# A change to a kernel

A Trainium2 kernel in raw Bass. Each change is traced through the code before it is run; then its result is given, and at the end why.

## The inputs

The reference program's inputs, by name, type and shape:

~~~text
x: float32 [16, 56, 128]
ctx_1024: float32 [16, 1500, 128]
mask_Bx1xSxS2_if1: int32 [16, 1, 56, 1500]
g_xattn: float32 [2]
g_ffn: float32 [2]
L0_xattn_Wv: float32 [8, 8]
L0_xattn_Wk: float32 [8, 8]
L0_xattn_Wq: float32 [8, 8]
L0_xattn_Wo: float32 [128, 128]
L0_xattn_bo: float32 [128]
L0_ffn_gate_w: float32 [128, 8]
L0_ffn_sh_gate: float32 [128, 256]
L0_ffn_sh_up: float32 [128, 256]
L0_ffn_sh_down: float32 [256, 128]
L0_ffn_rt_gate: float32 [8, 128, 256]
L0_ffn_rt_up: float32 [8, 128, 256]
L0_ffn_rt_down: float32 [8, 256, 128]
L1_xattn_Wq: float32 [1024, 128]
L1_xattn_bq: float32 [1024]
L1_xattn_Wkv: float32 [2048, 128]
L1_xattn_bkv: float32 [2048]
L1_xattn_Wo: float32 [128, 1024]
L1_xattn_bo: float32 [128]
L1_ffn_w_gate: float32 [512, 128]
L1_ffn_w_up: float32 [512, 128]
L1_ffn_w_down: float32 [128, 512]
~~~

## The kernel

This version passes the check below. Parts that the changes do not touch are left out, as marked.

~~~python
import concourse.bass as bass
from concourse import mybir
from contextlib import ExitStack
import struct
F32 = mybir.dt.float32
F16 = mybir.dt.float16
BF16 = mybir.dt.bfloat16
I32 = mybir.dt.int32
ALU = mybir.AluOpType
ACT = mybir.ActivationFunctionType
AX = mybir.AxisListType
def wait(engine, semaphore, value):
    if not isinstance(value, int) or value > 0:
        engine.wait_ge(semaphore, value)
def flamingo_kernel(nc, x, ctx_in, mask, g_xattn, g_ffn,
                    wv0, wk0, wq0, wo0, bo0, gate_w, sh_gate, sh_up, sh_down, rt_gate, rt_up, rt_down,
                    wq1, bq1, wkv1, bkv1, wo1, bo1, w_gate, w_up, w_down, out):
    B, S, E = x.shape
    S2 = ctx_in.shape[1]
    H = 16
    D0 = E // H
    D1 = wq1.shape[0] // H
    KC = 12
    KP = S2 // KC
    ROWS = H * S
    NTOK = B * S
    TT = NTOK // 128
    HALF = NTOK // 2
    G = 4
    HG = H // G
    GC = HG * S
    T0 = 8
    R0 = 2 * S
    HALF_ROWS = ROWS // 2
# ... lines 35 to 38 left out
    T1 = ROWS // 128
    UC = KC // 2
    NE = gate_w.shape[1]
# ... lines 42 to 44 left out
    JC = INNER1 // 128
# ... lines 46 to 48 left out
    SCALE1 = float(D1) ** -0.5
    PSCALE = 2.0 ** 14
    W_SCALE = 2.0 ** 8
    ROUND = 1.5 * 2.0 ** 23
    LAST = B // 2 - 1
    EARLY = (B - 2) * S // 128
    ctx = ExitStack()
    with ctx:
        def sb(name, shape, dt=F32):
            return ctx.enter_context(nc.sbuf_tensor(name, shape, dt))
        sems = {}
        def sem(name):
            if name not in sems:
                sems[name] = ctx.enter_context(nc.semaphore(name))
            return sems[name]
        ident = sb("ident", [128, 128])
        ident16 = sb("ident16", [128, 128], F16)
        ones_f = sb("ones_f", [128, 128])
# ... lines 67 to 73 stand in the diff
        expert_row = sb("expert_row", [NE, NE, 128], F16)
# ... lines 75 to 100 left out
        wg_sb = sb("wg_sb", [128, 3, JC, 128])
# ... lines 102 to 111 left out
        h_deq = sb("h_deq", [128, TT])
# ... lines 113 to 119 stand in the diff
        REGION = 35072
        region = sb("region", [128, REGION])
        at = [0]
        def carve(shape, dt=F32):
            size = 1
            for n in shape[1:]:
                size *= n
            words = size if dt in (F32, I32) else (size + 1) // 2
            t = region[0:shape[0], at[0]:at[0] + words]
            at[0] += words
            assert at[0] <= REGION, at[0]
            if dt is not F32:
                t = t.bitcast(dt)
            if len(shape) > 2:
# ... lines 134 to 140 stand in the diff
        out0_w = carve([128, 4, 128])
        c_sum = [carve([KP, 8, 32]) for _ in range(2)]
        any_row = [carve([KP, S]) for _ in range(2)]
        u_raw = [carve([128, R0]) for _ in range(2)]
# ... lines 145 to 157 stand in the diff
        c_pv = [carve([KP, KC, 8, 32]) for _ in range(2)]
        sum_6 = carve([KP, 6, E])
        spread_w = carve([128, 4, 32])
        at[0] = before_p0
# ... lines 162 to 168 left out
        at[0] = 0
        wo1_sb = carve([128, 8, 128])
        wq1_sb = carve([128, 8, 128])
        wk1_sb = carve([128, 8, 128])
        wv1_sb = carve([128, 8, 128])
        wo1_t = carve([128, 8, 128])
# ... lines 175 to 180 left out
        at[0] = 0
        q1 = carve([128, 2, B, ROWS], F16)
# ... lines 183 to 197 stand in the diff
        xs_split = carve([128, 2, NTOK], F16)
# ... lines 199 to 203 left out
        act_split = [carve([128, 2, 512], F16) for _ in range(3)]
# ... lines 205 to 210 stand in the diff
        xq = carve([128, TT, E], BF16)
# ... lines 212 to 214 left out
        silu1 = carve([128, 2, INNER1])
# ... lines 216 to 221 stand in the diff
            t = pair(u).rearrange("p a b -> p (a b)")
            return t if dt is F32 else t.bitcast(dt)
# ... lines 224 to 234 stand in the diff
        def ring0(*what):
            return pair(RING0.index(what))
        def wait_ring0(pe, b, par, *what):
            k, at_b, at_par = RING0.index(what) - 2, b, par
            while True:
# ... lines 240 to 261 left out
                else:
                    pe.wait_ge(sem("neg_row0"), at_b * 2 + (n + 2))
# ... lines 264 to 301 stand in the diff
            engine.sem_inc(sem(f"passed_{name}"), 1)
        def batches(engine, body):
            body(0, 0, True, False)
            body(1, 1, False, False)
            with engine.Fori(1, LAST) as i:
                body(i * 2, 0, False, False)
                body(i * 2 + 1, 1, False, False)
            body(B - 2, 0, False, False)
            body(B - 1, 1, False, True)
# ... lines 311 to 317 left out
        FFN_HALVES = [(0, 512), (512, NTOK)]
# ... lines 319 to 325 stand in the diff
        assert EARLY == TT - 1
# ... lines 327 to 334 left out
                wait_apart(sp, "sp", (sem("low0"), b - 1))
                wait_apart(sp, "sp", (sem("c_sum0"), b - 1))
            else:
                wait_apart(sp, "sp", (sem("split_done1"), b - 1))
# ... lines 339 to 341 left out
            wait_apart(sp, "sp", (sem("mask_done"), b))
            for two in range(2):
                sp.dma_start(mask_in[two * S:(two + 1) * S, :], mask[b, 0]).then_inc(sem("mask_in"), 16)
        def sync_stack(sp, b, par):
            wait_apart(sp, "sp", (sem("st0"), (b - 1) * (2 * NP)))
            for g in range(G):
                if g % 2 == 0:
                    wait_apart(sp, "sp", (sem(f"ct_done0_{g // 2}"), b + 1))
                rows = 64 * (g % 2)
                sp.dma_start(c_stack[par][0:64, g], c_t0[rows:rows + 64, g // 2]).then_inc(sem(f"stack{par}_{g}"), 16)
                sp.dma_start(c_stack[par][64:96, g], c_t0[rows:rows + 32, g // 2]).then_inc(sem(f"stack{par}_{g}"), 16)
        def sync_keep(sp, b, par):
# ... lines 354 to 359 stand in the diff
            for n, w in enumerate((wq0, wk0, wv0)):
                sp.dma_start(w8[:, n, :], w.unsqueeze(0).broadcast_to((H, D0, D0))).then_inc(sem("in_w8"), 16)
# ... lines 362 to 390 left out
            sync_keep(sp, 0, 0)
# ... lines 392 to 398 stand in the diff
                sp.dma_start(out.rearrange("b s e -> (b s) e")[128 * t:128 * (t + 1), :], x_tok[:, t, :])\
                    .then_inc(sem("stored"), 16)
            sp.wait_ge(sem("stored"), 16 * TT)
        def pool_rstd(pool, number, tiles_before, tiles):
            a, z = tiles
            pool.wait_ge(sem("ln_var"), tiles_before + z - a)
# ... lines 405 to 413 stand in the diff
            for m in (bq1_pad, ident, ident16, ident_b, expert_row, spread_w, row_of):
# ... lines 415 to 421 left out
                                   pattern=[[-1, 128]], channel_multiplier=1).then_inc(sem("const"), 1)
            pool.affine_select(out=head_of[:], in_=head_of[:], compare_op=ALU.is_ge, fill=0.0, base=0,
                               pattern=[[-D0, H]], channel_multiplier=1).then_inc(sem("const"), 1)
            pool.affine_select(out=place[:], in_=place[:], compare_op=ALU.is_ge, fill=0.0, base=0,
                               pattern=[[-D0, HG], [1, 32]], channel_multiplier=0).then_inc(sem("const"), 1)
            pool.affine_select(out=spread_w[:], in_=spread_w[:], compare_op=ALU.not_equal, fill=1.0, base=0,
                               pattern=[[-32, 4], [0, 32]], channel_multiplier=1).then_inc(sem("const"), 1)
            pool.affine_select(out=row_of[:], in_=row_of[:], compare_op=ALU.not_equal, fill=1.0, base=0,
                               pattern=[[0, H // 2], [-1, S]], channel_multiplier=1).then_inc(sem("const"), 1)
            pool.wait_ge(sem("const"), 7)
            pool.affine_select(out=head_of[:], in_=head_of[:], compare_op=ALU.is_ge, fill=0.0, base=D0 - 1,
                               pattern=[[D0, H]], channel_multiplier=-1).then_inc(sem("const"), 1)
            pool.affine_select(out=place[:], in_=place[:], compare_op=ALU.is_ge, fill=0.0, base=D0 - 1,
                               pattern=[[D0, HG], [-1, 32]], channel_multiplier=0).then_inc(sem("const"), 1)
            pool.affine_select(out=expert_row[:], in_=expert_row[:], compare_op=ALU.not_equal, fill=1.0, base=0,
                               pattern=[[-1, NE], [0, 128]], channel_multiplier=1).then_inc(sem("const"), 1)
            pool_rstd(pool, 0, 0, (0, TT))
# ... lines 439 to 445 stand in the diff
                high, low = c_split0[0:KP, :, :, 0, :], c_split0[0:KP, :, :, 1, :]
# ... lines 447 to 519 left out
            for r in range(2 * NE):
                if r == NE + 6:
# ... lines 522 to 528 stand in the diff
            pe.wait_ge(sem("ln_norm"), TT * (layer + 1))
            wait(pe, sem("const"), 1)
# ... lines 531 to 533 left out
        def pe_block_turn(pe, ready, tiles, where, name="block_ready"):
# ... lines 535 to 537 left out
        def pe_norm_half(pe, tiles):
            pe.wait_ge(sem("ln_norm"), TT * 2 + tiles[-1] + 1)
            for t in tiles:
                pe.transpose(in_bank_7(t), x_norm[:, t, :], ident[:]).then_inc(sem("ln_turned"), 1)
        def pe_rows0(pe, b, par, t):
            if t % 2 == 0:
# ... lines 544 to 550 stand in the diff
# ... lines 551 to 558 left out
        def pe_st0(pe, b, par, h, i):
            wait_ring0(pe, b, par, "s", h, i)
            if i == 0:
                pe.wait_ge(sem("neg_row0"), b * 2 + (h + 1))
# ... lines 563 to 574 stand in the diff
            if i == 0:
                wait(pe, sem("u_raw0"), b * 2 + h)
# ... lines 577 to 599 left out
        def pe_prep0(pe, b, n, place):
            pe.wait_ge(sem("low0"), b + 1)
            if isinstance(b, int) and b == 0 and n == 0:
                pe.wait_ge(sem("const"), 3)
            into = place.rearrange("p a b -> p (a b)").bitcast(F16)
            for c in range(KC):
# ... lines 606 to 638 stand in the diff
                last = pe.matmul(projected1().rearrange("p (b s) -> p b s", b=2),
                                 out1_w[:, h, :], u1[:, :, S * h:S * (h + 1)], start=(h == 0), stop=(h == H - 1))
# ... lines 641 to 670 stand in the diff
        def _(pe):
# ... lines 672 to 679 left out
            for n in range(2 * H):
# ... lines 681 to 693 left out
                if n == 20:
                    pe.wait_ge(sem("w0_out_sb"), 1)
# ... lines 696 to 701 stand in the diff
            pe_neg0(pe, 0, 0, 0, pair(0))
# ... lines 703 to 747 left out
            def heads4(two, k, n, lhs, rhs, name):
                rows = slice(64 * two, 64 * two + 64)
                for j in range(4):
                    last = pe.matmul(bank[:, n, 128 * j:128 * (j + 1)], lhs[rows, 4 * k + j, :], rhs[rows, 4 * k + j, :],
# ... lines 752 to 765 stand in the diff
            for t in range(TT):
# ... lines 767 to 774 stand in the diff
# ... lines 775 to 868 left out
            def layer1(b, par, first, last):
                for t in range(T1):
                    if t < T1 - 1:
# ... lines 872 to 895 stand in the diff
# ... lines 896 to 910 left out
                    pe.wait_ge(sem("residual"), 3 * TT)
# ... lines 912 to 916 left out
# ... lines 917 to 923 stand in the diff
# ... lines 924 to 951 left out
        def act_block1(act, b):
            act.wait_ge(sem("projected1"), b)
            act.activation(block_t[:, bass.ds((b - 2) * S, 2 * S)], projected1(),
# ... lines 955 to 971 stand in the diff
            if grp == 0 and par == 0:
                wait(act, sem("projected1"), b)
            act.activation(u1[:, par, 128 * a:128 * z], bank[:, U_BANK, 0:128 * (z - a)], ACT.Copy, scale=1.0 / PSCALE)\
# ... lines 975 to 983 stand in the diff
                for g in (2 * n, 2 * n + 1):
# ... lines 985 to 996 stand in the diff
# ... lines 997 to 1052 left out
            for n in range(2):
                act.copy(wo1_t[:, 4 * n:4 * n + 4, :].rearrange("p a b -> p (a b)"), bank[:, 3 + n, :]).then_inc(sem("w1_t"), 1)
            def heads_out(dst, two, k, n, name, scale):
# ... lines 1056 to 1068 stand in the diff
            act.wait_ge(sem("in_down0"), 32)
# ... lines 1070 to 1132 left out
            for n in range(2 * H):
# ... lines 1134 to 1137 left out
                act.activation(q1[:, 0, 8 * half:8 * half + 8, S * h:S * (h + 1)],
                               bank[:, n % 4, 0:HALF].rearrange("p (b s) -> p b s", s=S), ACT.Identity,
                               bias=q_bias[:, h:h + 1]).then_inc(sem("q1_high"), 1)
                if n == 1:
                    block_out(1)
# ... lines 1143 to 1167 stand in the diff
# ... lines 1168 to 1182 left out
                    act.wait_ge(sem("block_done1"), B)
# ... lines 1184 to 1192 left out
                    dve.wait_ge(sem("residual"), TT * (layer - 1) + t + 1)
# ... lines 1194 to 1206 left out
                                         ALU.mult, ALU.add).then_inc(sem("residual"), 1)
# ... lines 1208 to 1233 left out
        def dve_context(dve, layer, halves):
            for n in halves:
                dve.wait_ge(sem(f"ct_turned{layer}"), n + 1)
# ... lines 1237 to 1268 stand in the diff
            dve.wait_ge(sem("const"), 10)
# ... lines 1270 to 1417 left out
            for n in range(2 * H):
# ... lines 1419 to 1421 left out
                dve.scalar_tensor_tensor(q1[:, 1][part], bank[:, n % 4, 0:HALF].rearrange("p (b s) -> p b s", s=S),
                                         q_bias[:, h:h + 1], q1[:, 0][part], ALU.add, ALU.subtract).then_inc(sem("q1_low"), 1)
                if n == 4:
                    dve_residual(dve, 2 * TT, 2, range(4, TT), in_bank_7)
# ... lines 1426 to 1451 stand in the diff
                done = 9 * call
# ... lines 1453 to 1476 left out
            for t in range(TT):
# ... lines 1478 to 1486 left out
                dve.scalar_tensor_tensor(a, bank[:, 2 * (t % 2) + 1, :], x_deq[:, t, 1:2], silu1[:, t % 2, :],
# ... lines 1488 to 1504 stand in the diff
# ... lines 1505 to 1524 left out
~~~

## The check

Each version is built for the chip and then run in the instruction-level simulator with its race detector on. The run must end, and the outputs must be finite and agree with the reference within bounds. A version can fail by a data race, a semaphore race, a deadlock, NaN or inf, wrong values, a read of memory that it has not written, or a refusal by the build. The simulator fills memory that was never written with NaN and refuses most reads of bytes that still belong to an earlier tile.

## Change 1, to the kernel above

~~~diff
--- before.py
+++ after.py
@@ -67,7 +67,7 @@
         half_neg = sb("half_neg", [128, TT])
         head_of = sb("head_of", [128, H])
         place = sb("place", [128, HG, 32])
-        row_of = sb("row_of", [S, H // 2, S], BF16)
+        row_of = sb("row_of", [R0, H // 2, S], BF16)
         negc = sb("negc", [R0, 4], F16)
         none_valid = sb("none_valid", [S, 1], F16)
         expert_id = sb("expert_id", [128, NE])
@@ -113,7 +113,6 @@
         c_in = [sb(f"c_in{p}", [KP, KC, E]) for p in range(2)]
         e_row = [sb(f"e_row{p}", [128, S2]) for p in range(2)]
         neg_max = sb("neg_max", [128, T0])
-        bank_max = sb("bank_max", [128, T1, 3])
         row_sum = sb("row_sum", [128, T0])
         row_inv = sb("row_inv", [128, T0])
         masked = e_row[0][0:R0, :]
@@ -134,7 +133,8 @@
                 dims = [f"d{n}" for n in range(len(shape) - 1)]
                 t = t.rearrange(f"p ({' '.join(dims)}) -> p {' '.join(dims)}", **dict(zip(dims, shape[1:])))
             return t
-        q0 = carve([97, B, ROWS], F16)
+        q0_flat = carve([97, B * ROWS + 128 - R0], F16)
+        q0 = q0_flat[:, 0:B * ROWS].rearrange("q (b r) -> q b r", b=B)
         c_stack = [carve([97, G, KC, 128], F16) for _ in range(2)]
         hole_at = at[0]
         u0 = carve([128, 2, 2, R0])
@@ -145,13 +145,14 @@
         inv_b = carve([128, R0])
         sum_3 = carve([KP, 3, E])
         sum_1 = carve([KP, E])
-        split_at = hole_at + KC * G * 64
+        split_at = B * ROWS + H * 128
         assert at[0] <= split_at
         at[0] = split_at
         c_split0 = carve([128, KC, G, 2, 32], F16)
         c_t0 = carve([128, 2, KC, 128], F16)
         mask_in = carve([R0, S2], I32)
-        mask_bias = [carve([R0, KC, KP], BF16) for _ in range(2)]
+        mask_flat = [carve([R0, S2 + 4], BF16) for _ in range(2)]
+        mask_bias = [m[:, 0:S2].rearrange("q (c k) -> q c k", c=KC) for m in mask_flat]
         before_p0 = at[0]
         p0 = carve([KP, KC, HALF_ROWS])
         after_p0 = at[0]
@@ -183,15 +184,14 @@
         out1_w = carve([128, H, 128])
         assert queries_dead <= (B - 3) * ROWS // 2 and scores_dead <= hole_at
         assert at[0] == split_at
-        c_split1 = carve([128, KC, 2, E], F16)
-        c_keep1 = [carve([128, KC, 2, E], F16)[0:KP],
+        c_split1 = carve([128, 2, KC, E], F16)
+        c_keep1 = [carve([128, 2, KC, E], F16)[0:KP],
                    g_w[:].rearrange("p e i -> p (e i)")[0:KP, 0:KC * E].bitcast(F16)
-                   .rearrange("p (c n e) -> p c n e", c=KC, n=2)]
+                   .rearrange("p (n c e) -> p n c e", c=KC, n=2)]
         c_t1 = [carve([128, 2, KC, 128], F16) for _ in range(2)]
         GROUPS1 = [(0, 4), (4, T1)]
         before_p1 = at[0]
-        p_high1 = [carve([KP, KC, 128 * (b - a)], F16) for a, b in GROUPS1]
-        p_low1 = [carve([KP, KC, 128 * (b - a)], F16) for a, b in GROUPS1]
+        p1 = [carve([128, 2, KC, 128 * (b - a)], F16) for a, b in GROUPS1]
         u1 = carve([128, 2, ROWS])
         at[0] = before_p1
         a1_w = carve([128, H, 128])
@@ -205,6 +205,9 @@
         g_flat, u_flat = (w[:].rearrange("p e i -> p (e i)") for w in (g_w, u_w))
         words = 3 * JC * 128
         w_round = g_flat[:, 0:words].rearrange("p (n j h) -> p n j h", n=3, j=JC)
+        tern_words = words // 2
+        halves1 = [t.bitcast(F16).rearrange("p (n c k) -> p n c k", n=2, c=KC)
+                   for t in (u_flat[:, tern_words:tern_words + KC * 128], wg_sb[:].rearrange("p n j h -> p (n j h)"))]
         w_tern, w_tern_t = (t.bitcast(BF16).rearrange("p (n j h) -> p n j h", n=3, j=JC)
                             for t in (g_flat[:, words:words + words // 2], u_flat[:, 0:words // 2]))
         at[0] = 0
@@ -216,6 +219,10 @@
         act1 = carve([128, 2, INNER1])
         bank = ctx.enter_context(nc.psum_tensor("bank", [128, 8, 512], F32))
         U_BANK = 7
+        T_BANK = 6
+        def score_banks1(par, t):
+            first = 3 * ((t + par) % 2)
+            return bank[:, first:first + 3, 0:4 * KP]
         def pair(u):
             return bank[:, 3 + 2 * (u % 2):5 + 2 * (u % 2), :]
         def pair_flat(u, dt=F32):
@@ -224,11 +231,6 @@
         def pair_chunks(u, cols):
             return pair_flat(u)[0:KP, 0:UC * 128].rearrange("p (c n) -> p c n", n=128)[:, :, 0:cols]
         block = ctx.enter_context(nc.Block())
-        turns = [[("turn", t, 0), ("turn", t, 1)] for t in range(T1)]
-        PROJ, NONE, PREP_0, PREP_1 = ("proj", 0, 0), ("none", 0, 0), ("prep", 0, 0), ("prep", 1, 0)
-        PROJ_AT, PREP_AT = 3, {1: (3, 4)}
-        UNITS = {(1, par): sum(turns[:4], []) + [PREP_0] + turns[4] + [PREP_1] + sum(turns[5:], [])
-                 for par in range(2)}
         RING0 = [("s", 0, 0), ("prep", 0), ("s", 0, 1), ("spread", 0), ("s", 0, 2), ("prep", 1), ("s", 0, 3), ("s", 0, 4),
                  ("s", 0, 5), ("neg", 0), ("s", 1, 0), ("s", 1, 1), ("spread", 1), ("s", 1, 2), ("s", 1, 3), ("s", 1, 4),
                  ("s", 1, 5), ("neg", 1)]
@@ -264,38 +266,6 @@
                     if n == 1:
                         pe.wait_ge(sem("any_row0"), at_b + 2)
                 return
-        def unit_no(layer, par, what):
-            return UNITS[layer, par].index(what)
-        def consumed(layer, b, what):
-            kind, n, u = what
-            if kind == "turn":
-                return sem(f"low_done{layer}"), b * (2 * T1) + 2 * n + u + 1
-            if isinstance(b, int) and b == B - 1:
-                return sem("residual"), 2 * TT + EARLY
-            return sem(f"ct_done{layer}_{n}"), b + 2
-        def wait_pair(engine, layer, b, par, what):
-            units = UNITS[layer, par]
-            k, back = units.index(what) - 2, 0
-            while True:
-                if k < 0:
-                    back, par = back + 1, 1 - par
-                    units = UNITS[layer, par]
-                    k += len(units)
-                before = units[k]
-                fixed = isinstance(b, int)
-                if fixed and b - back < 0:
-                    n = k - (len(units) - 2)
-                    if n in (0, 1):
-                        wait(engine, sem(f"ct_done{layer}_{n}"), 1)
-                    return
-                absent = fixed and (b - back == B or (before[0] == "proj" and b - back == 0)
-                                    or (before[0] == "prep" and b - back == B - 1 and (layer, before) != (1, PREP_0)))
-                if absent or before[0] == "none":
-                    k -= 2
-                    continue
-                s, v = consumed(layer, b - back, before)
-                wait(engine, s, v)
-                return
         def wait_apart(engine, name, *waits):
             for semaphore, count in waits:
                 wait(engine, semaphore, count)
@@ -319,7 +289,7 @@
         def in_banks_56(t):
             return bank[:, 5 + t // 4, 128 * (t % 4):128 * (t % 4 + 1)]
         def early_turned(t):
-            return pair_flat(unit_no(1, 1, PREP_0))[:, 128 * t:128 * (t + 1)]
+            return bank[:, U_BANK if t < 4 else T_BANK, 128 * (t % 4):128 * (t % 4 + 1)]
         def late_turned(t):
             return bank[:, 7, 128:256]
         LATE_AT = 3
@@ -354,6 +324,22 @@
             wait_apart(sp, "sp", (sem("split_done1"), b + 1))
             wait_apart(sp, "sp", (sem("pv_done1"), 2 * (b - 1)))
             sp.dma_start(c_keep1[par], c_split1[0:KP]).then_inc(sem("kept1"), 16)
+        def turned1(b, par, t):
+            return sem(f"turned1_{(t + par) % 2}"), 56 * (b - par) + 16 * ((T1 * par + t) // 2 + 1)
+        def sync_turn1(sp, b, par, t):
+            grp = 0 if t < GROUPS1[1][0] else 1
+            first = GROUPS1[grp][0]
+            if t == first:
+                wait_apart(sp, "sp", (sem("pv_done1"), 2 * (b - 1) + grp + 1))
+            wait_apart(sp, "sp", (sem("low_done1"), b * T1 + t + 1))
+            sp.dma_start_transpose(p1[grp][:, 1, :, 128 * (t - first):128 * (t - first + 1)],
+                                   halves1[(t + par) % 2][:, 1].rearrange("p c k -> p (c k)"))\
+                .then_inc(turned1(b, par, t)[0], 16)
+        def sync_turn_context1(sp, b, par):
+            wait_apart(sp, "sp", (sem("split_done1"), b + 1))
+            wait_apart(sp, "sp", (sem("scores1"), (b - 1) * T1))
+            sp.dma_start_transpose(c_t1[par].rearrange("p n c k -> p (n c) k"), c_split1.rearrange("p n c e -> p (n c e)"))\
+                .then_inc(sem("c_turned1"), 16)
         @block.sync
         def _(sp):
             load(sp, "in_x", [(x_tok[:], x.rearrange("b s e -> (b s) e").rearrange("(t p) e -> p t e", p=128))])
@@ -392,7 +378,12 @@
             def layer1(b, par, first, last):
                 if not last:
                     sync_load_context(sp, 1, b + 1, 1 - par)
-                    sync_keep(sp, b + 1, 1 - par)
+                for t in range(T1):
+                    sync_turn1(sp, b, par, t)
+                    if t == 2 and not last:
+                        sync_turn_context1(sp, b + 1, 1 - par)
+                    if t == GROUPS1[1][0] and not last:
+                        sync_keep(sp, b + 1, 1 - par)
             batches(sp, layer1)
             for t in range(TT):
                 sp.wait_ge(sem("final"), t + 1)
@@ -405,9 +396,13 @@
             pool.tensor_scalar(rstd[:, a:z], mean_var[:, a:z, 1], EPS, None, ALU.add).then_inc(sem("ln_eps"), 1)
             pool.wait_ge(sem("ln_eps"), number + 1)
             pool.tensor_tensor(rstd[:, a:z], rstd[:, a:z], half_neg[:, a:z], ALU.pow).then_inc(sem("ln_rstd"), 1)
+        def pool_high1(pool, b, par, t):
+            wait_apart(pool, "pool", (sem("inv_done1"), 2 * (b * T1 + t) + 2), (sem("turned_high1"), 2 * (b * T1 + t - 1)))
+            pool.tensor_scalar(halves1[(t + par) % 2][:, 0, :, 0:KP], e_row[(t + par) % 2][:].rearrange("p (c k) -> p c k", c=KC),
+                               row_inv[:, t:t + 1], None, ALU.mult).then_inc(sem("high_done1"), 1)
         def pool_context1(pool, b, par):
             pool.wait_ge(sem("high1"), b + 1)
-            pool.tensor_tensor(c_split1[0:KP, :, 1, :], c_in[par][:], c_split1[0:KP, :, 0, :], ALU.subtract)\
+            pool.tensor_tensor(c_split1[0:KP, 1], c_in[par][:], c_split1[0:KP, 0], ALU.subtract)\
                 .then_inc(sem("split_done1"), 1)
         @block.gpsimd
         def _(pool):
@@ -439,7 +434,9 @@
             pool.memset(c_split0[:], 0.0).then_inc(sem("pad0"), 1)
             for e in range(NE):
                 pool.memset(expert_id[:, e:e + 1], float(e - NE)).then_inc(sem("const"), 1)
-            pool.wait_ge(sem("pad0"), 1)
+            for p in range(2):
+                pool.memset(mask_flat[p][:, S2:S2 + 4], 0.0).then_inc(sem("pad0"), 1)
+            pool.wait_ge(sem("pad0"), 3)
             def split0(b, par):
                 wait_apart(pool, "pool", (sem(f"ctx_in0_{par}"), per_use(b, par, 16)), (sem("ct_turned0"), 2 * b))
                 source = c_in[par][:].rearrange("p c (g d) -> p c g d", g=G)
@@ -522,7 +519,12 @@
                     pool_rstd(pool, 2, 2 * TT, (0, 4))
                 expert_tokens(r)
             pool_rstd(pool, 3, 2 * TT + 4, (4, TT))
-            batches(pool, lambda b, par, first, last: None if last else pool_context1(pool, b + 1, 1 - par))
+            def layer1(b, par, first, last):
+                for t in range(T1):
+                    pool_high1(pool, b, par, t)
+                    if t == 2 and not last:
+                        pool_context1(pool, b + 1, 1 - par)
+            batches(pool, layer1)
             pool_rstd(pool, 4, 3 * TT, (0, EARLY))
             pool_rstd(pool, 5, 3 * TT + EARLY, (EARLY, TT))
         def pe_norm_t(pe, layer):
@@ -544,7 +546,7 @@
                 pe.wait_ge(sem(f"stack{par}_{t // 2}"), per_use(b, par, 32))
             wait(pe, sem("max_done0"), b * T0 + t)
             for k in range(3):
-                last = pe.matmul(bank[0:R0, k, 0:4 * KP], q0[0:96, b, R0 * t:R0 * (t + 1)],
+                last = pe.matmul(bank[:, k, 0:4 * KP], q0_flat[0:96, bass.ds(b * ROWS + R0 * t, 128)],
                                  c_stack[par][0:96, t // 2, 4 * k:4 * k + 4, 0:KP], start=True, stop=True)
             last.then_inc(sem("scores0"), 1)
         def pe_neg0(pe, b, par, h, place):
@@ -563,12 +565,12 @@
                 pe.wait_ge(sem("mask_done"), b + 1)
             for n in range(2):
                 c = 2 * i + n
-                into = ring0("s", h, i)[0:KP, n, :]
-                pe.matmul(into[:, 0:HALF_ROWS], mask_bias[par][0:S, c, :], row_of[:].rearrange("p h s -> p (h s)"),
+                into = ring0("s", h, i)[:, n, :]
+                pe.matmul(into[:, 0:HALF_ROWS], mask_flat[par][:, KP * c:KP * c + 128], row_of[:].rearrange("p h s -> p (h s)"),
                           start=True, stop=False)
                 for g in range(2):
                     rows = HALF_ROWS * h + GC * g
-                    last = pe.matmul(into[:, GC * g:GC * (g + 1)], c_stack[par][0:97, 2 * h + g, c, 0:KP],
+                    last = pe.matmul(into[:, GC * g:GC * (g + 1)], c_stack[par][0:97, 2 * h + g, c, :],
                                      q0[0:97, b, rows:rows + GC], start=False, stop=(g == 1))
             last.then_inc(sem("st0"), 1)
         def pe_pv0(pe, b, par, h, i):
@@ -606,33 +608,28 @@
                 last = pe.transpose(into[:, 128 * c:128 * (c + 1)],
                                     c_split0[:, c, 2 * n:2 * n + 2].rearrange("p g two d -> p (g two d)"), ident16[:])
             last.then_inc(sem("ct_turned0"), 1)
-        def pe_turn(pe, layer, b, par, t, parts=(0, 1)):
-            if 0 in parts:
-                pe.wait_ge(sem("norm_done1"), b * T1 + t + 1)
-            for u in parts:
-                wait_pair(pe, layer, b, par, ("turn", t, u))
-                n = unit_no(layer, par, ("turn", t, u))
-                for c in range(UC):
-                    k = UC * u + c
-                    last = pe.transpose(pair(n)[0:KP, c // 4, 128 * (c % 4):128 * (c % 4 + 1)],
-                                        e_row[(t + par) % 2][:, KP * k:KP * (k + 1)], ident[:])
-                last.then_inc(sem(f"turned{layer}"), 1)
-        def pe_prep(pe, layer, b, par, halves):
-            for n in halves:
-                if isinstance(b, int) and b == 0:
-                    if n == 0:
-                        wait(pe, sem("const"), 3)
-                else:
-                    wait_pair(pe, layer, b - 1, 1 - par, ("prep", n, 0))
-                pe.wait_ge(sem("split_done1" if n else "high1"), b + 1)
-                no = unit_no(layer, 1 - par, ("prep", n, 0)) if not (isinstance(b, int) and b == 0) else \
-                    n
+        def pe_prep(pe):
+            for n in range(2):
+                pe.wait_ge(sem("split_done1" if n else "high1"), 1)
                 for c in range(KC):
-                    src = c_split1[:, c, n, :]
-                    last = pe.transpose(pair_flat(no, F16)[:, 128 * c:128 * (c + 1)], src, ident16[:])
-                last.then_inc(sem(f"ct_turned{layer}"), 1)
+                    last = pe.transpose(pair_flat(n, F16)[:, 128 * c:128 * (c + 1)], c_split1[:, n, c, :], ident16[:])
+                last.then_inc(sem("ct_turned1"), 1)
         def projected1():
-            return bank[:, U_BANK, 0:2 * S]
+            return bank[:, T_BANK, 0:2 * S]
+        def turned_half1():
+            return bank[:, T_BANK, :].bitcast(F16)[:, 0:UC * 128]
+        def pe_turn1(pe, b, par, t, u, after_proj=False):
+            if u == 0:
+                pe.wait_ge(sem("high_done1"), b * T1 + t + 1)
+            wait(pe, sem("high_copied1"), 2 * (b * T1 + t) + u)
+            if after_proj:
+                pe.wait_ge(sem("block_done1"), b)
+            if isinstance(b, int) and (b, t, u) == (B - 1, 1, 0):
+                pe.wait_ge(sem("residual"), 2 * TT + EARLY)
+            for c in range(UC):
+                last = pe.transpose(turned_half1()[:, 128 * c:128 * (c + 1)], halves1[(t + par) % 2][:, 0, UC * u + c, :],
+                                    ident16[:])
+            last.then_inc(sem("turned_high1"), 1)
         def pe_proj1(pe, b):
             pe.wait_ge(sem("u_done1"), b * 2)
             for h in range(H):
@@ -641,30 +638,32 @@
             last.then_inc(sem("projected1"), 2)
         def pe_scores1(pe, b, par, t):
             if t == 0:
-                for n in range(2):
-                    pe.wait_ge(sem(f"ct_done1_{n}"), b + 1)
-            wait(pe, sem("exp_done1"), b * T1 + t)
+                if isinstance(b, int) and b == 0:
+                    for n in range(2):
+                        pe.wait_ge(sem(f"ct_done1_{n}"), 1)
+                else:
+                    pe.wait_ge(sem("c_turned1"), b * 16)
+            wait(pe, sem("exp_done1"), b * T1 + t - 1)
             for k in range(3):
                 for ql, cl in ((0, 0), (0, 1), (1, 0)):
-                    last = pe.matmul(bank[:, k, 0:4 * KP], q1[:, ql, b, 128 * t:128 * (t + 1)],
+                    last = pe.matmul(score_banks1(par, t)[:, k, :], q1[:, ql, b, 128 * t:128 * (t + 1)],
                                      c_t1[par][:, cl, 4 * k:4 * k + 4, 0:KP],
                                      start=(ql == 0 and cl == 0), stop=(ql == 1))
-                last.then_inc(sem("scores1"), 1)
+            last.then_inc(sem("scores1"), 1)
         def pe_pv1(pe, b, par, grp, first, end):
             a, z = GROUPS1[grp]
             cols = 128 * (z - a)
             if first == 0:
-                pe.wait_ge(sem("low_done1"), b * (2 * T1) + 2 * z)
-                wait(pe, sem("u_done1"), b * 2 + grp)
-                if grp == 0 and par == 0:
-                    wait(pe, sem("block_done1"), b)
-            if first == 0 and grp == 0:
-                pe.wait_ge(sem("kept1"), (b + 1) * 16)
+                for t in (z - 2, z - 1):
+                    pe.wait_ge(*turned1(b, par, t))
+                pe.wait_ge(sem("high_copied1"), 2 * (b * T1 + z))
+                wait(pe, sem("u_done1"), 2 * b + grp)
+                if grp == 0:
+                    pe.wait_ge(sem("kept1"), (b + 1) * 16)
             for c in range(first, end):
-                for cl, p in ((0, p_high1), (0, p_low1), (1, p_high1)):
-                    last = pe.matmul(bank[:, U_BANK, 0:cols], c_keep1[par][:, c, cl, :], p[grp][:, c, :],
-                                     start=(c == 0 and cl == 0 and p is p_high1),
-                                     stop=(c == KC - 1 and cl == 1))
+                for cl, pl in ((0, 0), (0, 1), (1, 0)):
+                    last = pe.matmul(bank[:, U_BANK, 0:cols], c_keep1[par][:, cl, c, :], p1[grp][0:KP, pl, c, :],
+                                     start=(c == 0 and cl + pl == 0), stop=(c == KC - 1 and cl == 1))
             if end == KC:
                 last.then_inc(sem("pv_done1"), 1)
         @block.tensor
@@ -696,6 +695,7 @@
                     for k in range(2):
                         pe_prep0(pe, 0, k, pair(k))
             pe.wait_ge(sem("q0_low"), 2 * H)
+            pe.wait_ge(sem("const_set"), 3)
             for t in range(4):
                 pe_rows0(pe, 0, 0, t)
             pe.wait_ge(sem("ct_done0_0"), 1)
@@ -752,14 +752,14 @@
                                      start=True, stop=True)
                 last.then_inc(sem(name), 1)
             for k, two, n in ((0, 0, 7), (0, 1, 2), (1, 0, 0), (1, 1, 1)):
-                heads4(two, k, n, wq1_sb, wk1_sb, "a1_made")
+                heads4(two, k, n, wq1_sb, wk1_sb, "heads_made")
             pe.wait_ge(sem("w1_t"), 2)
-            heads4(0, 0, 3, wv1_sb, wo1_t, "w1_out")
-            heads4(1, 0, 4, wv1_sb, wo1_t, "w1_out")
+            heads4(0, 0, 3, wv1_sb, wo1_t, "heads_made")
+            heads4(1, 0, 4, wv1_sb, wo1_t, "heads_made")
             pe.wait_ge(sem("residual"), TT)
-            heads4(0, 1, 5, wv1_sb, wo1_t, "w1_out")
-            heads4(1, 1, 6, wv1_sb, wo1_t, "w1_out")
-            pe.wait_ge(sem("a1_sb"), 4)
+            heads4(0, 1, 5, wv1_sb, wo1_t, "heads_made")
+            heads4(1, 1, 6, wv1_sb, wo1_t, "heads_made")
+            pe.wait_ge(sem("heads_sb"), 4)
             pe_norm_t(pe, 1)
             pe.wait_ge(sem("in_ffn0"), 16 * 5)
             pe.wait_ge(sem("ln_t"), 4)
@@ -767,8 +767,8 @@
                 last = pe.matmul(bank[:, 2, NE * t:NE * (t + 1)], x_norm_t[:, 128 * t:128 * (t + 1)],
                                  gate_w_sb[:], start=True, stop=True)
             last.then_inc(sem("logits"), 1)
-            pe.wait_ge(sem("w1_out_sb"), 4)
-            pe_prep(pe, 1, 0, 0, (0, 1))
+            pe.wait_ge(sem("heads_sb"), 8)
+            pe_prep(pe)
             pe.wait_ge(sem("one_hot"), 1)
             for t in range(TT):
                 last = pe.transpose(bank[0:NE, t // 4, 128 * (t % 4):128 * (t % 4 + 1)], one_hot[:, t, :], ident[:])
@@ -872,24 +872,37 @@
                         pe_scores1(pe, b, par, t + 1)
                     elif not last:
                         pe_scores1(pe, b + 1, 1 - par, 0)
-                    pe_turn(pe, 1, b, par, t, (0,))
-                    if t == 0:
-                        pe_turn(pe, 1, b, par, t, (1,))
-                    if t < 3 and not first:
-                        pe_pv1(pe, b - 1, 1 - par, 1, 4 * t, 4 * t + 4)
-                    if t >= 4:
-                        pe_pv1(pe, b, par, 0, 4 * (t - 4), 4 * (t - 3))
-                    if t > 0:
-                        pe_turn(pe, 1, b, par, t, (1,))
-                    if t == PROJ_AT and par == 0 and not first:
+                    turn = (b, par, t - 1) if t > 0 else (b - 1, 1 - par, T1 - 1)
+                    has_turn = not (first and t == 0)
+                    proj = t == T1 - 1 and par == 0 and not first
+                    if t >= 5:
+                        product = (b, par, 0, 4 * (t - 5))
+                    elif t == 0:
+                        product = (b - 1, 1 - par, 0, 8)
+                    else:
+                        product = (b - 1, 1 - par, 1, 4 * (t - 2))
+                    has_product = t != 1 and (t >= 5 or not first)
+                    if proj:
+                        pe.wait_ge(sem("high_copied1"), 2 * (b * T1 + t - 1))
                         pe_proj1(pe, b)
-                    if t in PREP_AT[1] and not last:
-                        pe_prep(pe, 1, b + 1, 1 - par, (PREP_AT[1].index(t),))
-                    if t == PREP_AT[1][0] and last:
-                        wait_pair(pe, 1, b, par, PREP_0)
+                    elif has_turn:
+                        pe_turn1(pe, *turn, 0)
+                    if has_product:
+                        pe_pv1(pe, *product, product[3] + 2)
+                    if has_turn:
+                        pe_turn1(pe, *turn, 0 if proj else 1, proj)
+                    if has_product:
+                        pe_pv1(pe, *product[:3], product[3] + 2, product[3] + 4)
+                    if proj:
+                        pe_turn1(pe, *turn, 1)
+                    if last and t == 1:
+                        pe.wait_ge(sem("u_done1"), 2 * b - 1)
+                        pe.wait_ge(sem("high_copied1"), 2 * (b * T1 + 1))
                         pe_block_turn(pe, B - 2, range(EARLY), early_turned, "block_done1")
             batches(pe, layer1)
-            pe_pv1(pe, B - 1, 1, 1, 0, 7)
+            pe_turn1(pe, B - 1, 1, T1 - 1, 0)
+            pe_pv1(pe, B - 1, 1, 0, 8, KC)
+            pe_turn1(pe, B - 1, 1, T1 - 1, 1)
             def up1(t):
                 wait(pe, sem("act1"), t - 1)
                 for n in range(2):
@@ -917,7 +930,7 @@
             for t in range(EARLY):
                 last = pe.transpose(bank[:, 4, :].bitcast(BF16)[:, 128 * t:128 * (t + 1)], xq[:, t, :], ident_b[:])
             last.then_inc(sem("xq_turned"), 1)
-            pe_pv1(pe, B - 1, 1, 1, 7, KC)
+            pe_pv1(pe, B - 1, 1, 1, 0, KC)
             pe.wait_ge(sem("xq_t"), 1)
             up1(0)
             for t in range(TT):
@@ -955,17 +968,17 @@
                            ACT.Identity, bias=bias1[:]).then_inc(sem("block_done1"), 2)
         def act_exp1(act, b, par, t):
             act.wait_ge(sem("max_done1"), b * T1 + t + 1)
-            wait(act, sem("turned1"), (b * T1 + t - 1) * 2)
-            act.activation(e_row[(t + par) % 2][:], bank[:, 0:3, 0:4 * KP], ACT.Exp, bias=neg_max[:, t:t + 1],
-                           accum_out=row_sum[:, t:t + 1]).then_inc(sem("exp_done1"), 1)
+            wait(act, sem("low_done1"), b * T1 + t - 1)
+            act.activation(e_row[(t + par) % 2][:].rearrange("p (a k) -> p a k", a=3), score_banks1(par, t), ACT.Exp,
+                           bias=neg_max[:, t:t + 1], accum_out=row_sum[:, t:t + 1]).then_inc(sem("exp_done1"), 1)
         def act_high1(act, b, par, t, u):
-            grp = 0 if t < 4 else 1
+            grp = 0 if t < GROUPS1[1][0] else 1
             at = t - GROUPS1[grp][0]
-            act.wait_ge(sem("turned1"), (b * T1 + t) * 2 + u + 1)
+            act.wait_ge(sem("turned_high1"), 2 * (b * T1 + t) + u + 1)
             if at == 0 and u == 0:
-                wait(act, sem("pv_done1"), (b - 1) * 2 + grp + 1)
-            act.copy(p_high1[grp][:, UC * u:UC * (u + 1), 128 * at:128 * (at + 1)],
-                     pair_chunks(unit_no(1, par, ("turn", t, u)), 128)).then_inc(sem("high_done1"), 1)
+                wait(act, sem("pv_done1"), 2 * (b - 1) + grp + 1)
+            act.copy(p1[grp][:, 0, UC * u:UC * (u + 1), 128 * at:128 * (at + 1)],
+                     turned_half1().rearrange("p (c r) -> p c r", c=UC)).then_inc(sem("high_copied1"), 1)
         def act_u1(act, b, par, grp):
             a, z = GROUPS1[grp]
             act.wait_ge(sem("pv_done1"), b * 2 + grp + 1)
@@ -975,9 +988,11 @@
                 .then_inc(sem("u_done1"), 1)
         def act_split1(act, b, par):
             act.wait_ge(sem(f"ctx_in1_{par}"), per_use(b, par, 16))
-            wait(act, sem("ct_turned1"), 2 * b)
-            wait(act, sem("kept1"), 16 * b)
-            act.copy(c_split1[0:KP, :, 0, :], c_in[par][:]).then_inc(sem("high1"), 1)
+            if not (isinstance(b, int) and b == 0):
+                act.wait_ge(sem("ct_turned1"), 2)
+                wait(act, sem("c_turned1"), 16 * (b - 1))
+                act.wait_ge(sem("kept1"), 16 * b)
+            act.copy(c_split1[0:KP, 0], c_in[par][:]).then_inc(sem("high1"), 1)
         def act_context0(act, b, par, n, place):
             act.wait_ge(sem("ct_turned0"), 2 * b + n + 1)
             if not (isinstance(b, int) and b == 0):
@@ -985,12 +1000,6 @@
                     act.wait_ge(sem(f"stack{1 - par}_{g}"), per_use(b - 1, 1 - par, 32))
             act.copy(c_t0[:, n].rearrange("p c k -> p (c k)"),
                      place.rearrange("p a b -> p (a b)").bitcast(F16)[:, 0:KC * 128]).then_inc(sem(f"ct_done0_{n}"), 1)
-        def act_context1(act, b, par, n):
-            act.wait_ge(sem("ct_turned1"), 2 * b + n + 1)
-            wait(act, sem("scores1"), (b - 1) * (3 * T1))
-            act.copy(c_t1[par][:, n].rearrange("p c k -> p (c k)"),
-                     pair_flat(unit_no(1, 1 - par, ("prep", n, 0)), F16)[:, 0:KC * 128])\
-                .then_inc(sem(f"ct_done1_{n}"), 1)
         @block.scalar
         def _(act):
             def load_table(function):
@@ -1056,13 +1065,13 @@
                 act.activation(dst[:].rearrange("p (k two) e -> p two k e", two=2)[:, two, 4 * k:4 * k + 4, :],
                                bank[:, n, :].rearrange("p (k e) -> p k e", k=4), ACT.Copy, scale=scale).then_inc(sem(name), 1)
             for i, (k, two, n) in enumerate(((0, 0, 7), (0, 1, 2), (1, 0, 0), (1, 1, 1))):
-                act.wait_ge(sem("a1_made"), i + 1)
-                heads_out(a1_w, two, k, n, "a1_sb", SCALE1)
+                act.wait_ge(sem("heads_made"), i + 1)
+                heads_out(a1_w, two, k, n, "heads_sb", SCALE1)
             act_split1(act, 0, 0)
             act_norm_t(act, 1)
             for i, (k, two, n) in enumerate(((0, 0, 3), (0, 1, 4), (1, 0, 5), (1, 1, 6))):
-                act.wait_ge(sem("w1_out"), i + 1)
-                heads_out(out1_w, two, k, n, "w1_out_sb", 1.0)
+                act.wait_ge(sem("heads_made"), i + 5)
+                heads_out(out1_w, two, k, n, "heads_sb", 1.0)
             act.wait_ge(sem("top"), 1)
             act.activation(score[:], top[:], ACT.Exp, scale=-1.0).then_inc(sem("score_exp"), 1)
             load_table(ACT.Silu)
@@ -1143,25 +1152,32 @@
             load_table(ACT.Exp)
             def layer1(b, par, first, last):
                 for t in range(T1):
-                    if t == 0 and not first:
+                    if t == 1 and not first:
                         act_u1(act, b - 1, 1 - par, 0)
-                    if t == 3 and not first:
+                    if t == 5 and not first:
                         act_u1(act, b - 1, 1 - par, 1)
-                    if t == 1 and not last:
+                    if t == 2 and not last:
                         act_split1(act, b + 1, 1 - par)
-                    if t == PROJ_AT + 1 and par == 0 and not first:
+                    turn = (b, par, t - 1) if t > 0 else (b - 1, 1 - par, T1 - 1)
+                    has_turn = not (first and t == 0)
+                    proj = t == T1 - 1 and par == 0 and not first
+                    if proj:
                         act_block1(act, b)
-                    act_high1(act, b, par, t, 0)
+                    elif has_turn:
+                        act_high1(act, *turn, 0)
                     if t < T1 - 1:
                         act_exp1(act, b, par, t + 1)
                     elif not last:
                         act_exp1(act, b + 1, 1 - par, 0)
-                    act_high1(act, b, par, t, 1)
-                    if t in PREP_AT[1] and not last:
-                        act_context1(act, b + 1, 1 - par, PREP_AT[1].index(t))
+                    if proj:
+                        act_high1(act, *turn, 0)
+                    if has_turn:
+                        act_high1(act, *turn, 1)
             act_exp1(act, 0, 0, 0)
             batches(act, layer1)
+            act_high1(act, B - 1, 1, T1 - 1, 0)
             act_u1(act, B - 1, 1, 0)
+            act_high1(act, B - 1, 1, T1 - 1, 1)
             load_table(ACT.Silu)
             act.wait_ge(sem("xq_turned"), 1)
             act.copy(xq_t[:, 0:EARLY].rearrange("p a b -> p (a b)"), bank[:, 4, 0:64 * EARLY].bitcast(BF16)).then_inc(sem("xq_t"), 1)
@@ -1237,32 +1253,32 @@
                 dve.tensor_copy((c_t0 if layer == 0 else c_t1[0])[:, n].rearrange("p c k -> p (c k)"),
                                 pair_flat(n, F16)[:, 0:KC * 128]).then_inc(sem(f"ct_done{layer}_{n}"), 1)
         def dve_max1(dve, b, par, t):
-            for k in range(3):
-                dve.wait_ge(sem("scores1"), (b * T1 + t) * 3 + k + 1)
-                dve.tensor_reduce(bank_max[:, t, k:k + 1], bank[:, k, 0:4 * KP], AX.X, ALU.max, negate=True)\
-                    .then_inc(sem("bank_max"), 1)
-            dve.wait_ge(sem("bank_max"), (b * T1 + t) * 3 + 3)
+            dve.wait_ge(sem("scores1"), b * T1 + t + 1)
             wait(dve, sem("exp_done1"), (b - 1) * T1 + t + 1)
-            dve.tensor_reduce(neg_max[:, t:t + 1], bank_max[:, t, :], AX.X, ALU.min).then_inc(sem("max_done1"), 1)
-        def dve_norm1(dve, b, par, t):
+            dve.tensor_reduce(neg_max[:, t:t + 1], score_banks1(par, t), AX.XY, ALU.max, negate=True)\
+                .then_inc(sem("max_done1"), 1)
+        def dve_inv1(dve, b, par, t):
             dve.wait_ge(sem("exp_done1"), b * T1 + t + 1)
+            dve.tensor_scalar(row_sum[:, t:t + 1], row_sum[:, t:t + 1], 1.0 / PSCALE, None, ALU.mult).then_inc(sem("inv_done1"), 1)
+            dve.wait_ge(sem("inv_done1"), 2 * (b * T1 + t) + 1)
+            wait(dve, sem("high_done1"), (b - 1) * T1 + t + 1)
             dve.reciprocal(row_inv[:, t:t + 1], row_sum[:, t:t + 1]).then_inc(sem("inv_done1"), 1)
-            dve.wait_ge(sem("inv_done1"), b * T1 + t + 1)
-            e = e_row[(t + par) % 2][:]
-            dve.tensor_scalar(e, e, row_inv[:, t:t + 1], PSCALE, ALU.mult, ALU.mult).then_inc(sem("norm_done1"), 1)
-        def dve_low1(dve, b, par, t, u):
-            grp = 0 if t < 4 else 1
-            at = t - GROUPS1[grp][0]
-            dve.wait_ge(sem("high_done1"), (b * T1 + t) * 2 + u + 1)
-            part = (slice(None), slice(UC * u, UC * (u + 1)), slice(128 * at, 128 * (at + 1)))
-            dve.tensor_tensor(p_low1[grp][part], pair_chunks(unit_no(1, par, ("turn", t, u)), 128),
-                              p_high1[grp][part], ALU.subtract).then_inc(sem("low_done1"), 1)
+        def dve_low1(dve, b, par, t):
+            dve.wait_ge(sem("high_done1"), b * T1 + t + 1)
+            if not (isinstance(b, int) and b == 0 and t < 2):
+                ready, count = turned1(b, par, t)
+                dve.wait_ge(ready, count - 16)
+            half = halves1[(t + par) % 2]
+            dve.scalar_tensor_tensor(half[:, 1, :, 0:KP], e_row[(t + par) % 2][:].rearrange("p (c k) -> p c k", c=KC),
+                                     row_inv[:, t:t + 1], half[:, 0, :, 0:KP], ALU.mult, ALU.subtract)\
+                .then_inc(sem("low_done1"), 1)
         @block.vector
         def _(dve):
             fold_twice = struct.unpack("<f", struct.pack("<I", 0x54005400))[0]
             for p in range(2):
                 row = c_stack[p][96:97].rearrange("p g c k -> p (g c k)").bitcast(F32)
-                dve.memset(row, fold_twice).then_inc(sem("fold_const"), 1)
+                dve.memset(row, fold_twice).then_inc(sem("const_set"), 1)
+            dve.memset(q0_flat[:, B * ROWS:], 0.0).then_inc(sem("const_set"), 1)
             dve_stats(dve, 0, range(TT))
             dve_norm(dve, 0, range(TT))
             dve.wait_ge(sem("in_w8"), 16 * 3)
@@ -1426,26 +1442,24 @@
                     dve_stats(dve, 2, range(4, TT))
                 if n == 9:
                     dve_norm(dve, 3, range(4, TT))
-            LATE_LOW = (0, 1, 5)
+            for half in halves1:
+                for n in range(2):
+                    dve.memset(half[:, n, :, KP:128], 0.0).then_inc(sem("const_set"), 1)
+            dve.wait_ge(sem("const_set"), 7)
             dve_max1(dve, 0, 0, 0)
-            dve_norm1(dve, 0, 0, 0)
             def layer1(b, par, first, last):
                 for t in range(T1):
                     nxt = (b, par, t + 1) if t < T1 - 1 else (b + 1, 1 - par, 0)
-                    if last and t == PREP_AT[1][0] + 1:
+                    dve_inv1(dve, b, par, t)
+                    if not (last and t == T1 - 1):
+                        dve_max1(dve, *nxt)
+                    dve_low1(dve, b, par, t)
+                    if last and t == 1:
                         dve_residual(dve, 2 * TT + EARLY, 1, range(EARLY), early_turned)
+                    if last and t == 3:
                         dve_stats(dve, 3, range(EARLY))
                     if last and t == T1 - 1:
                         dve_norm(dve, 4, range(EARLY))
-                    if not (last and t == T1 - 1):
-                        dve_max1(dve, *nxt)
-                    if t - 1 in LATE_LOW:
-                        dve_low1(dve, b, par, t - 1, 1)
-                    dve_low1(dve, b, par, t, 0)
-                    if not (last and t == T1 - 1):
-                        dve_norm1(dve, *nxt)
-                    if t not in LATE_LOW:
-                        dve_low1(dve, b, par, t, 1)
             batches(dve, layer1)
             def quantise(call, a, z):
                 dve.wait_ge(sem("ln_norm"), 3 * TT + z)
@@ -1488,17 +1502,17 @@
                                          ALU.mult, ALU.mult).then_inc(sem("act1"), 1)
                 dve.wait_ge(sem("act1"), t + 1)
                 dve.tensor_reduce(h_amax[:, t:t + 1], a, AX.X, ALU.max, apply_absolute_value=True).then_inc(sem("hq_s"), 1)
-                dve.wait_ge(sem("hq_s"), 5 * t + 1)
+                dve.wait_ge(sem("hq_s"), 6 * t + 1)
                 dve.tensor_scalar(h_amax[:, t:t + 1], h_amax[:, t:t + 1], 1e-5, 1.0 / 127.0, ALU.max, ALU.mult)\
                     .then_inc(sem("hq_s"), 1)
-                dve.wait_ge(sem("hq_s"), 5 * t + 2)
+                dve.wait_ge(sem("hq_s"), 6 * t + 2)
                 dve.reciprocal(h_qscale[:, t:t + 1], h_amax[:, t:t + 1]).then_inc(sem("hq_s"), 1)
                 dve.tensor_scalar(h_deq[:, t:t + 1], h_amax[:, t:t + 1], down_scale[:], None, ALU.mult).then_inc(sem("hq_s"), 1)
-                dve.wait_ge(sem("hq_s"), 5 * t + 4)
+                dve.wait_ge(sem("hq_s"), 6 * t + 4)
                 dve.tensor_scalar(a, a, h_qscale[:, t:t + 1], ROUND, ALU.mult, ALU.add).then_inc(sem("hq_s"), 1)
-                dve.wait_ge(sem("hq_s"), 5 * t + 5)
-                dve.tensor_scalar(a, a, -ROUND, 127.0, ALU.add, ALU.min).then_inc(sem("hq_r"), 1)
-                dve.wait_ge(sem("hq_r"), t + 1)
+                dve.wait_ge(sem("hq_s"), 6 * t + 5)
+                dve.tensor_scalar(a, a, -ROUND, 127.0, ALU.add, ALU.min).then_inc(sem("hq_s"), 1)
+                dve.wait_ge(sem("hq_s"), 6 * t + 6)
                 wait(dve, sem("hq_turned"), t - 1)
                 dve.tensor_scalar(hq[:, t % 2, :], a, -128.0, None, ALU.max).then_inc(sem("hq"), 1)
                 if t >= 1:
~~~

### Trace

1. The diff in order.
 - `row_of` grows to R0 partitions. `bank_max` is removed. `q0_flat` gets 128-R0 extra columns. `split_at` is rewritten. `mask_flat` gets S2+4 columns.
 - `c_split1`, `c_keep1` and `p1` change layout. `halves1` is placed over `u_w` and `wg_sb`.
 - PSUM in layer 1: scores in banks 0-2 or 3-5, `T_BANK` 6, `U_BANK` 7. The `UNITS` and `wait_pair` machinery is removed, and `early_turned` moves to banks 7 and 6.
 - SP gets `sync_turn1` and `sync_turn_context1` (DMA transposes). Pool gets `pool_high1` and two mask pad memsets.
 - PE gets wider layer 0 operands, `pe_turn1`, and new `pe_scores1`/`pe_pv1`. ACT drops `act_context1`. DVE gets `dve_inv1`, a one-piece `dve_low1` and new memsets.
 - `heads_made`/`heads_sb` replace four names, `const_set` replaces `fold_const`, and `hq_s` goes to six per tile.

2. Shapes. Products at t=5, t=6 and the next t=0 start at chunks 0, 4 and 8, so T1=7, ROWS=896, S=56, R0=112. TT-1=EARLY fits B=16. `halves1` from `wg_sb` needs 3·JC·128=1536, so JC=4. The last mask slice ends at 11·KP+128=1503, inside S2+4=1504, for KP=125 and S2=1500.

3. Does the region fit, in words? `q0_flat` takes 7176 and the two stacks 6144, so `hole_at`=13320. The hole holds 448+512+512+112+224+112+384+128=2432, giving 15752, under `split_at`=14336+2048=16384. Then 1536+1536+1500+1504 gives 22460, `p0` 5376 gives 27836, and `c_pv`, `sum_6`, `spread_w` add 7040: 34876, below 35072. In layer 1, 14336+2048=16384; adding 1536+1536+3072 gives 22528; `p1` takes 6144+4608 and `u1` 1792, exactly 35072. The assert allows equality.

4. Layer 0: are the wider reads written? At b=15, t=7 the q0 slice is 14224..14352, and the tail 14336..14352 is set by the DVE memset; PE waits `const_set` 3 (two fold rows plus this one). Other tails read the next query columns, covered by `q0_low` 2·H. `row_of` is memset whole, and p-s is never 0 for p≥56, so rows 56..111 stay zero. The upper mask rows exist because `mask_in` is loaded twice. Mask pads are memset before `pad0` 3, which Pool waits for before `split0`, and PE waits `low0`. `c_t0` and the fold row fill all 128 columns of `c_stack`. `S` accumulation keeps start=True on a 128-partition output. No unwritten byte appears.

5. Heads: PE gives `heads_made` 4, then 2, then 2. ACT waits 1..4 and 5..8. PE waits `heads_sb` 4 before `pe_norm_t` and 8 before `pe_prep`; ACT produces the first four before `act_norm_t`. The counts close.

6. Do layer 1 scores overrun live banks? Tile g=7b+t uses set g%2. `scores(t+1)` waits `exp_done1` 7b+t, so tile t-1 has left that set. At b=0, t=1 there is no wait, and banks 3-5 may have been used by q1 projections (bank 3). Scores read `q1[:,1]`, whose last write by DVE follows its read of bank 3 and the ACT high half. The PE wait for it is in left-out lines, but the operand itself needs it.

7. Softmax data. `exp(t+1)` waits `low_done1` 7b+t: tile t-1 has left its `e_row`. `inv_done1` rises twice per tile; DVE waits 2g+1, Pool 2g+2. Pool also waits `turned_high1` 2(g-1), so tile g-2's high half was transposed. `row_sum/PSCALE` then reciprocal gives PSCALE/sum, at most 16384 after multiplication, inside fp16. Pool touches SBUF only. `low` is e·inv minus high, as before. Pads of all four halves are memset and DVE waits `const_set` 7 = 3+4; `inv_done1`, `high_done1` and `low_done1` carry this order on.

8. DMA semaphores: can two in-flight transposes share one? g=0 gives `turned1_0` 16; g=7 (b=1, par=1, t=0) gives `turned1_1` 16·4=64. `dve_low1` waits count-16=48 there, the completion of g=5. So the next DMA on that semaphore starts only after the former is whole. `c_turned1` for context b is met before `act_split1` of b+1 (16·b), and `kept1` likewise. The Trainium skill's DMA page warns that two transposing streams corrupt each other; every transpose printed is issued by SP, one stream, and sources are 2-byte with 128 partitions. The output [128,12,128] is indexed key, chunk, row, matching `p1`; the context one matches [e, n·c, k].

9. WAR on `p1` and `c_keep1`. SP at t=0 waits `pv_done1` 2(b-1)+1, at t=4 2b; ACT's first copies wait the same. `sync_keep(b+1)` waits 2b, both groups of b-1. `c_t1` of b+1 waits `scores1` 7b, batch b-1 finished.

10. Could these waits close a cycle? For b=5: group 0 of batch 4 finishes at PE t=0, freeing DMA 0; group 1 runs at t=2..4, needing `u_done1` 9 from ACT t=1 and tile 6 copied at ACT t=0. It frees DMA 4, which low(6) needs. ACT t=2 splits context 6, needing `kept1` 96 and `c_turned1` 80, both from layer 4. Pool then lowers it after high(2), and SP reads it after DMA 2. None waits on a later step of itself.

11. `T_BANK` sharing. Turn (g,u) waits `high_copied1` 2g+u. At t=6, even b, PE waits copies through tile 4, projects after `u_done1` 2b (ACT t=5), and the next turn waits `block_done1` b. ACT does the block first, then exp, then both copies. Orders match.

12. Last batch: at t=1 early turns wait `u_done1` 29 and `high_copied1` 2·(105+1)=212. Bank 7 is idle (t=1 has no product) and bank 6 is drained. The next use, turn (15,1,0) at PE t=2, waits `residual` 2·TT+EARLY and stands before the bank 7 product. DVE does that residual after low(1), which needs nothing from PE t=2. `dve_norm` 4 after low(6) waits for Pool rstd, behind `pool_high1` of tile 6, already satisfiable.

13. Tail: PE turn(6,0), group 0 rest, turn(6,1); ACT copy, `u1`, copy: same order. The bank 4 transpose of `xq` follows low(6), hence exp(6) of banks 3-5. `projected1` now sits in bank 6 for the final block; what else uses bank 6 there is in left-out lines.

14. `halves1` overlay: `w_tern_t` ends at word 768, where the half begins. Earlier readers of those `u_w` words are in left-out lines. Remaining readers of `wg_sb` are in left-out lines. `hq_s` waits 6t+1, +2, +4, +5, +6 match six increments.

15. No printed line gives a fault. The riskiest new access is the DMA transpose reading `halves1` while DVE reuses it two tiles later, closed by `dve.wait_ge(ready, count - 16)`. The residual doubt is the unseen final use of bank 6, stale names in left-out lines, and the DMA transpose's acceptance of the strided destination. The forecast is a pass.

Verdict before the run: it passes the check (chance of passing: 77 in 100).

### Result

The version passed the check. It also gave the right result on a Trainium2 chip.

## Why change 1 passed

A near version failed with a data race:

~~~text
PsumBankConflict: PSUM bank conflict (core 0): DVE READ(bank) and the earlier PE WRITE(bank) both use PSUM bank 6, partitions 0-31, and nothing orders them: the earlier instruction is PE instruction #7772 and engine DVE is only synchronized with PE instructions through #7757.
Prior Instruction I-5639 :  PE Matmult out=[dt.float16@bank_set+6784:[[8192, 128], [1, 128]]] in=[dt.float16@ident16_set:[[128, 128], [1, 128]], dt.float16@u_w_set+2176:[[4608, 128], [1, 128]]] start_tensor_calc=True stop_tensor_calc=True is_transpose=True tile_size=(128, 128) tile_position=(0, 0)  update:S[turned_high1]++1
[cut]
~~~

From that version to this one:

~~~diff
--- before.py
+++ after.py
@@ -398,6 +398,5 @@
             pool.tensor_tensor(rstd[:, a:z], rstd[:, a:z], half_neg[:, a:z], ALU.pow).then_inc(sem("ln_rstd"), 1)
         def pool_high1(pool, b, par, t):
-            pool.wait_ge(sem("inv_done1"), 2 * (b * T1 + t) + 2)
-            wait(pool, sem("turned_high1"), 2 * (b * T1 + t - 1))
+            wait_apart(pool, "pool", (sem("inv_done1"), 2 * (b * T1 + t) + 2), (sem("turned_high1"), 2 * (b * T1 + t - 1)))
             pool.tensor_scalar(halves1[(t + par) % 2][:, 0, :, 0:KP], e_row[(t + par) % 2][:].rearrange("p (c k) -> p c k", c=KC),
                                row_inv[:, t:t + 1], None, ALU.mult).then_inc(sem("high_done1"), 1)
@@ -626,4 +625,6 @@
             if after_proj:
                 pe.wait_ge(sem("block_done1"), b)
+            if isinstance(b, int) and (b, t, u) == (B - 1, 1, 0):
+                pe.wait_ge(sem("residual"), 2 * TT + EARLY)
             for c in range(UC):
                 last = pe.transpose(turned_half1()[:, 128 * c:128 * (c + 1)], halves1[(t + par) % 2][:, 0, UC * u + c, :],
@@ -660,6 +661,4 @@
                 if grp == 0:
                     pe.wait_ge(sem("kept1"), (b + 1) * 16)
-                elif isinstance(b, int) and b == B - 2:
-                    pe.wait_ge(sem("residual"), 2 * TT + EARLY)
             for c in range(first, end):
                 for cl, pl in ((0, 0), (0, 1), (1, 0)):
~~~

The easiest place to break is bank 6 in the last batch. At `last and t == 1`, `pe_block_turn` writes `early_turned` into `U_BANK` and `T_BANK`, and DVE's residual reads both. At t=2, `pe_turn1(B-1, 1, 1, 0)` runs first and the group 1 product into bank 7 second.

The passing code waits for `residual` at `2 * TT + EARLY` = 20 inside `pe_turn1`, when `(b, t, u) == (B - 1, 1, 0)`. In-order PE then covers both banks.

The near version waited only in `pe_pv1` for batch B-2, group 1. That guards bank 7, but the bank 6 transposes had already been issued. Its message fits: output `bank+6784` is 6144 + 640, bank 6, chunk 5; input `u_w+2176` is 1536 + 640, chunk 5 of `halves1[0]`, updating `turned_high1`. That is tile 1, u=0. DVE was synchronized only through #7757, and the write was #7772. The DVE instruction is cut from the message; it is likely the residual's read.

The deciding rule comes from the message and the PSUM page: two engines on one bank and quadrant need an order. That page has the chip raise an error there; the near version on a chip is not run.

The trace in hindsight. The forecast was right. Step 12 decided it: it placed the `residual` wait before turn (15,1,0) and hence before the bank 7 product. Step 6 leans on a left-out PE wait for bank 3, and steps 13 and 14 leave the final use of bank 6 and the readers of `wg_sb` to left-out lines. The pass settles these for the simulator, and the stale names and strided transpose destination for the build and the simulator; the chip run also gave the right result. Step 15 ranked the DMA transpose of `halves1` as riskiest, while the near failure lay in bank 6.

To carry over. When a reused PSUM bank's guard is placed or moved, list every later read or write by another engine in each bank the reader covers and check that the wait stands before the first of them, not merely before the write to one bank.
